# Finer completion counts for the FFN output tiles, a split tail for the last group's result and stores, and a later first-turn ScalarE copy of the x tile

A Trainium2 kernel in raw Bass, reviewed for correctness before it was run.

## The reference

~~~python
import numpy as np
import jax
import jax.numpy as jnp
def _softmax(x, axis=-1):
    return jax.nn.softmax(x, axis=axis)
def _gelu(x):
    return jax.nn.gelu(x, approximate=True)
def _silu(x):
    return jax.nn.silu(x)
def _sigmoid(x):
    return jax.nn.sigmoid(x)
def _layernorm(x, axis=-1, eps=1e-05):
    m = jnp.mean(x, axis=axis, keepdims=True)
    v = jnp.var(x, axis=axis, keepdims=True)
    return (x - m) / jnp.sqrt(v + eps)
def _scatter_add(tgt, idx, src, axis=0):
    return tgt.at[idx].add(src)
def _segment_sum(src, seg, n):
    return jax.ops.segment_sum(src, seg, n)
kernel_name = 'mk_flamingo_gated_d1_seqx_r4_81bc9b'
def setup_inputs(seed: int=0):
    np.random.seed(seed)
    _w = jnp.asarray
    def _rec_inputs():
        import jax
        import jax.numpy as jnp
        _rk = jax.random.key(seed)
        x = 7.22e-05 + 1 * jax.random.normal(jax.random.fold_in(_rk, 1), (4, 1024, 256), jnp.float32)
        _lenS = 1024 - jax.random.randint(jax.random.fold_in(_rk, 7), (4,), 0, max(1, 1024 // 4) + 1, jnp.int32)
        _lenS2 = 154 - jax.random.randint(jax.random.fold_in(_rk, 8), (4,), 0, max(1, 154 // 4) + 1, jnp.int32)
        _ctx_1024P = jax.random.normal(jax.random.fold_in(_rk, 11), (4, 16, 256), jnp.float32)
        _ctx_1024c = jax.random.dirichlet(jax.random.fold_in(_rk, 511), 0.3 * jnp.ones((16,), jnp.float32), (4, 154))
        _ctx_1024t = jnp.einsum('bsk,bkd->bsd', _ctx_1024c, _ctx_1024P)
        _ctx_1024t = _ctx_1024t * jax.lax.rsqrt(jnp.mean(jnp.square(_ctx_1024t)) + 1e-12) * 0.953939
        ctx_1024 = 2.81802e-05 + 1.00001 * (_ctx_1024t + 0.3 * jax.random.normal(jax.random.fold_in(_rk, 611), (4, 154, 256), jnp.float32))
        _g = jax.random.normal(jax.random.fold_in(_rk, 9001), (2, 1), jnp.float32)
        _g = jnp.sign(_g) * jnp.maximum(jnp.abs(_g), 1.0) + (_g == 0) * 1.0
        g_xattn = _g[0]
        g_ffn = _g[1]
        return (x, ctx_1024, g_xattn, g_ffn)
    x, ctx_1024, g_xattn, g_ffn = _rec_inputs()
    def _L0_xattn_setup():
        import jax, jax.numpy as jnp
        import numpy as np
        B, T, S, D = (4, 512, 1024, 256)
        TOP_K = 32
        def _read(query, mem_state, top_k, Wq, bq, Wk, bk, Wv, bv, Wo, bo):
            b, t, d = query.shape
            s = mem_state.shape[1]
            scale = 1.0 / np.sqrt(d)
            q = query @ Wq.T + bq
            k = mem_state @ Wk.T + bk
            v = mem_state @ Wv.T + bv
            scores = jnp.einsum('btd,bsd->bts', q, k) * scale
            if top_k < s:
                vals, idx = jax.lax.top_k(scores, top_k)
                b_ix = jnp.arange(b)[:, None, None]
                t_ix = jnp.arange(t)[None, :, None]
                masked = jnp.full_like(scores, -jnp.inf)
                scores = masked.at[b_ix, t_ix, idx].set(vals)
            attn = jax.nn.softmax(scores, axis=-1)
            ctx = jnp.einsum('bts,bsd->btd', attn, v)
            return ctx @ Wo.T + bo
        key = jax.random.key(seed)
        ks = jax.random.split(key, 12)
        std = 0.02
        inp = {'query': jax.random.normal(ks[0], (B, T, D), dtype=jnp.float32), 'mem_state': jax.random.normal(ks[1], (B, S, D), dtype=jnp.float32), 'top_k': TOP_K, 'Wq': jax.random.normal(ks[2], (D, D), dtype=jnp.float32) * std, 'bq': jnp.zeros((D,), dtype=jnp.float32), 'Wk': jax.random.normal(ks[3], (D, D), dtype=jnp.float32) * std, 'bk': jnp.zeros((D,), dtype=jnp.float32), 'Wv': jax.random.normal(ks[4], (D, D), dtype=jnp.float32) * std, 'bv': jnp.zeros((D,), dtype=jnp.float32), 'Wo': jax.random.normal(ks[5], (D, D), dtype=jnp.float32) * std, 'bo': jnp.zeros((D,), dtype=jnp.float32)}
        return inp
    _L0_xattn_all = _L0_xattn_setup()
    _L0_xattn_in = {k: v for k, v in _L0_xattn_all.items() if k in ('Wq', 'bq', 'Wk', 'bk', 'Wv', 'bv', 'Wo', 'bo')}
    del _L0_xattn_all
    def _L0_ffn_setup():
        import jax, jax.numpy as jnp
        import numpy as np
        HIDDEN = 256
        INTER = 1024
        key = jax.random.key(seed)
        k1, k2, k3, k4, k5 = jax.random.split(key, 5)
        hidden_states = jax.random.normal(k1, (4, 512, HIDDEN), dtype=jnp.float32)
        W1 = jax.random.normal(k2, (HIDDEN, INTER), dtype=jnp.float32) * (1.0 / np.sqrt(HIDDEN))
        b1 = jax.random.normal(k3, (INTER,), dtype=jnp.float32) * 0.02
        W2 = jax.random.normal(k4, (INTER, HIDDEN), dtype=jnp.float32) * (1.0 / np.sqrt(INTER))
        b2 = jax.random.normal(k5, (HIDDEN,), dtype=jnp.float32) * 0.02
        return {'hidden_states': hidden_states, 'W1': W1, 'b1': b1, 'W2': W2, 'b2': b2}
    _L0_ffn_all = _L0_ffn_setup()
    _L0_ffn_in = {k: v for k, v in _L0_ffn_all.items() if k in ('W1', 'b1', 'W2', 'b2')}
    del _L0_ffn_all
    return {'x': x, 'ctx_1024': ctx_1024, 'g_xattn': g_xattn, 'g_ffn': g_ffn, 'L0_xattn_Wq': _L0_xattn_in['Wq'], 'L0_xattn_bq': _L0_xattn_in['bq'], 'L0_xattn_Wk': _L0_xattn_in['Wk'], 'L0_xattn_bk': _L0_xattn_in['bk'], 'L0_xattn_Wv': _L0_xattn_in['Wv'], 'L0_xattn_bv': _L0_xattn_in['bv'], 'L0_xattn_Wo': _L0_xattn_in['Wo'], 'L0_xattn_bo': _L0_xattn_in['bo'], 'L0_ffn_W1': _L0_ffn_in['W1'], 'L0_ffn_b1': _L0_ffn_in['b1'], 'L0_ffn_W2': _L0_ffn_in['W2'], 'L0_ffn_b2': _L0_ffn_in['b2']}
def reference(x, ctx_1024, g_xattn, g_ffn, L0_xattn_Wq, L0_xattn_bq, L0_xattn_Wk, L0_xattn_bk, L0_xattn_Wv, L0_xattn_bv, L0_xattn_Wo, L0_xattn_bo, L0_ffn_W1, L0_ffn_b1, L0_ffn_W2, L0_ffn_b2):
    import jax
    import jax.numpy as jnp
    def _L0_xattn_ref(query, mem_state, top_k, Wq, bq, Wk, bk, Wv, bv, Wo, bo):
        import jax, jax.numpy as jnp
        import numpy as np
        B, T, S, D = (4, 512, 1024, 256)
        TOP_K = 32
        def _read(query, mem_state, top_k, Wq, bq, Wk, bk, Wv, bv, Wo, bo):
            b, t, d = query.shape
            s = mem_state.shape[1]
            scale = 1.0 / np.sqrt(d)
            q = query @ Wq.T + bq
            k = mem_state @ Wk.T + bk
            v = mem_state @ Wv.T + bv
            scores = jnp.einsum('btd,bsd->bts', q, k) * scale
            if top_k < s:
                vals, idx = jax.lax.top_k(scores, top_k)
                b_ix = jnp.arange(b)[:, None, None]
                t_ix = jnp.arange(t)[None, :, None]
                masked = jnp.full_like(scores, -jnp.inf)
                scores = masked.at[b_ix, t_ix, idx].set(vals)
            attn = jax.nn.softmax(scores, axis=-1)
            ctx = jnp.einsum('bts,bsd->btd', attn, v)
            return ctx @ Wo.T + bo
        return _read(query, mem_state, top_k, Wq, bq, Wk, bk, Wv, bv, Wo, bo)
    def _L0_ffn_ref(hidden_states, W1, b1, W2, b2):
        import jax, jax.numpy as jnp
        import numpy as np
        HIDDEN = 256
        INTER = 1024
        h = jax.nn.relu(jnp.einsum('bsh,hi->bsi', hidden_states, W1) + b1)
        return jnp.einsum('bsi,ih->bsh', h, W2) + b2
    x = x + jnp.tanh(g_xattn[0]) * _L0_xattn_ref(_layernorm(x, axis=-1), ctx_1024, 32, L0_xattn_Wq, L0_xattn_bq, L0_xattn_Wk, L0_xattn_bk, L0_xattn_Wv, L0_xattn_bv, L0_xattn_Wo, L0_xattn_bo)
    x = x + jnp.tanh(g_ffn[0]) * _L0_ffn_ref(_layernorm(x, axis=-1), L0_ffn_W1, L0_ffn_b1, L0_ffn_W2, L0_ffn_b2)
    return x
_drawn_inputs = setup_inputs
def setup_inputs(seed=0):
    import zlib
    import numpy as np
    out = dict(_drawn_inputs(seed))
    spreads = {'L0_xattn_bq': (0.0, 0.727),
     'L0_xattn_bk': (0.0, 0.8),
     'L0_xattn_bv': (0.0, 0.306),
     'L0_xattn_bo': (0.0, 0.1)}
    factors = {'L0_ffn_b1': 5.14, 'L0_ffn_b2': 3.7}
    for name, (base, spread) in spreads.items():
        noise = np.random.default_rng([zlib.crc32(name.encode()), seed]).standard_normal(out[name].shape)
        drawn = base * np.exp(spread * noise) if base else spread * noise
        out[name] = jnp.asarray(drawn.astype(out[name].dtype))
    for name, factor in factors.items():
        out[name] = (out[name] * factor).astype(out[name].dtype)
    return out
~~~

## The kernel before

This version passed the check below.

Parts that the change does not touch are left out, as marked.

~~~python
import concourse.bass as bass
from concourse import mybir
from contextlib import ExitStack
B, T, S, D, F = 4, 1024, 154, 256, 1024
P = 128
TILES = 4
GROUP = TILES * P
GROUPS = B * T // GROUP
PER_BATCH = T // GROUP
KD = D // P
KF = F // P
HID_RING = 4
SR = S - P
TOPK = 32
ROUNDS = TOPK // 8
STEPS = 4 * ROUNDS + 1
SCALE = float(D) ** -0.5
EPS = 1e-5
WARM_UPS = 8
TAKEN = -3.4e38
PIECES = [(0, S), (S, B * S)]
def gated_block(nc, x, x_t, w_k, w_q, ctx_t, w_vo, small, w1, w2, out):
    f32, f32r = mybir.dt.float32, mybir.dt.float32r
    ALU, ACT = mybir.AluOpType, mybir.ActivationFunctionType
    stack = ExitStack()
    with stack:
        def sb(name, shape, dt=f32):
            return stack.enter_context(nc.sbuf_tensor(name, shape, dt))
        def bank(name):
            return stack.enter_context(nc.psum_tensor(name, [P, 512], f32))
        def sem(name):
            return stack.enter_context(nc.semaphore(name))
        with ExitStack() as early:
            def sb_early(name, shape, dt=f32):
                return early.enter_context(nc.sbuf_tensor(name, shape, dt))
# ... lines 36 to 107 left out
        sc_ps = [bank("sc_ps0"), bank("sc_ps1")]
        y_ps = [bank("y_ps0"), bank("y_ps1")]
        last_z_ps = z_ps + sc_ps
        k_ps = [z_ps, [y_ps[1], tr_ps[1]]]
        key_ps = [tr_ps, z_ps]
        k_loaded, q_loaded, vo_loaded, small_loaded = sem("k_loaded"), sem("q_loaded"), sem("vo_loaded"), sem("small_loaded")
# ... lines 114 to 126 left out
        vals_ps_made, vals_copied = sem("vals_ps_made"), sem("vals_copied")
        first_biased, others_biased = sem("first_biased"), sem("others_biased")
        vals_hi_made, vals_lo_made = sem("vals_hi_made"), sem("vals_lo_made")
        rest_moved = sem("rest_moved")
        w1_hi_made, w2_hi_made, b2_made = sem("w1_hi_made"), sem("w2_hi_made"), sem("b2_made")
        w1_lo_made, w2_lo_made = sem("w1_lo_made"), sem("w2_lo_made")
        stats1_step, norm1_step = sem("stats1_step"), sem("norm1_step")
        xt_hi_made, xt_lo_made = sem("xt_hi_made"), sem("xt_lo_made")
        first_xt_hi_made, first_xt_lo_made = sem("first_xt_hi_made"), sem("first_xt_lo_made")
        scores_made, scaled_part, scaled_made = sem("scores_made"), sem("scaled_part"), sem("scaled_made")
        topk_step, probs_made = sem("topk_step"), sem("probs_made")
        picked_made, rest_copied, inv_made = sem("picked_made"), sem("rest_copied"), sem("inv_made")
        pt_ps_made, pt_hi_made, pt_lo_made, att_made = sem("pt_ps_made"), sem("pt_hi_made"), sem("pt_lo_made"), sem("att_made")
        x2_made, stats2_step, norm2_step, x2n_made = sem("x2_made"), sem("stats2_step"), sem("norm2_step"), sem("x2n_made")
        x2nt_ps_made, x2nt_hi_made, x2nt_lo_made = sem("x2nt_ps_made"), sem("x2nt_hi_made"), sem("x2nt_lo_made")
        z_made, hid_made, hid_hi_made = sem("z_made"), sem("hid_made"), sem("hid_hi_made")
        hid_lo_made, last_lo_made = sem("hid_lo_made"), sem("last_lo_made")
        x2b_made, ffn_made, y_made, y_stored = sem("x2b_made"), sem("ffn_made"), sem("y_made"), sem("y_stored")
        vector_waited, pool_waited = sem("vector_waited"), sem("pool_waited")
        def above_zero(count):
            return not isinstance(count, int) or count > 0
        def apart(eng, waited, index):
            if not isinstance(index, int):
                eng.sem_inc(waited, 1)
        def sweep(eng, turn):
            turn(None, None, 0)
            turn(0, None, 1)
            turn(1, 0, 2)
            with eng.Fori(2, GROUPS - 1) as i:
                turn(i, i - 1, i + 1)
            turn(GROUPS - 1, GROUPS - 2, None)
            turn(None, GROUPS - 1, None)
        block = stack.enter_context(nc.Block())
        @block.sync
        def _(sp):
            def load_xt(i):
                if isinstance(i, int) and i == 1:
                    sp.wait_ge(first_xt_lo_made, 2)
                else:
                    sp.wait_ge(xt_lo_made, i - 1)
                sp.dma_start(xt_in[:], x_t[bass.ds(i, 1)].rearrange("a p k n -> p (a k) n")).then_inc(xt_loaded, 16)
            def load_x(i):
                sp.wait_ge(x_loaded, 16 * i)
                sp.dma_start(x_all[:, bass.ds(i, 1), :], x[bass.ds(i, 1)].rearrange("a p n -> p a n")).then_inc(x_loaded, 16)
            def store(i):
                for p in range(2):
                    cols = slice(2 * p * D, 2 * (p + 1) * D)
                    sp.wait_ge(y_made, 2 * i + p + 1)
                    sp.dma_start(out[bass.ds(i, 1), :, cols].rearrange("a p n -> p a n"),
                                 y[:, 2 * p:2 * p + 2, :].rearrange("p j d -> p (j d)").unsqueeze(1)).then_inc(y_stored, 16)
            sp.dma_start(wk_in[:], w_k).then_inc(k_loaded, 16)
            sp.dma_start(wq_in[:], w_q).then_inc(q_loaded, 16)
            sp.dma_start(x_all[:, 0, :], x[0]).then_inc(x_loaded, 16)
            sp.dma_start(xt_in[:], x_t[0]).then_inc(xt_loaded, 16)
            sp.dma_start(wvo_in[:], w_vo).then_inc(vo_loaded, 16)
            sp.dma_start(small_in[:], small).then_inc(small_loaded, 16)
            sp.dma_start(ctx_in[:, :, S:B * S], ctx_t[:, :, S:B * S]).then_inc(ctx_loaded[1], 16)
            sp.dma_start(w1_in[:], w1).then_inc(w1_loaded, 16)
            load_xt(1)
            sp.dma_start(w2_in[:], w2).then_inc(w2_loaded, 16)
            load_x(1)
            load_x(2)
            load_xt(2)
            sp.wait_ge(others_biased, 1)
            for b in range(1, B):
                for r in range(3):
                    sp.dma_start(stacked[32 * r:32 * (r + 1), b - 1, :], values[32 * (b - 1):32 * b, B + 1, :]).then_inc(rest_moved, 16)
            load_x(3)
            load_xt(3)
            store(0)
            with sp.Fori(4, GROUPS) as i:
                load_x(i)
                load_xt(i)
                store(i - 3)
            with sp.Fori(GROUPS - 3, GROUPS) as i:
                store(i)
            sp.wait_ge(y_stored, 2 * 16 * GROUPS)
        @block.tensor
        def _(pe):
            mm = pe.matmul
            def warm_up():
                pe.wait_ge(vector_zeroed, 1)
                for _ in range(WARM_UPS):
                    mm(y_ps[0][:, 0:P], ones[:], ones[:], start=True, stop=True)
            def project_keys(h, m):
                lo, hi = PIECES[h]
                if h == 0 and m == 0:
                    pe.wait_ge(k_loaded, 16)
                if m == 0:
                    pe.wait_ge(ctx_loaded[h], 16)
                for k in range(KD):
                    last = mm(k_ps[h][m][:, 0:hi - lo], wk_t[:, k, m * P:(m + 1) * P], ctx_in[:, k, lo:hi],
                              start=k == 0, stop=k == KD - 1)
                last.then_inc(k_proj_ps_made, 1)
            def fold_keys(h, m):
# ... lines 222 to 231 left out
            def bias_scores(h):
# ... lines 233 to 237 left out
                for k in range(KD):
                    last = mm(y_ps[1][:, 0:hi - lo], bq_wide[:, k, :], k_proj[:, k, lo:hi], start=k == 0, stop=k == KD - 1)
                last.then_inc(sbias_ps_made, 1)
            def fold_values(m):
# ... lines 242 to 245 left out
            def fold_value_bias():
                pe.wait_ge(wide_made, 2)
                for k in range(KD):
                    last = mm(y_ps[0][:, 0:D], bv_wide[:, k, :], wo_t[:, k, :], start=k == 0, stop=k == KD - 1)
                last.then_inc(wvo_ps_made, 1)
            def values_of(n):
# ... lines 252 to 294 left out
            def attend(a, p):
                pe.wait_ge(pt_lo_made, 4 * a + 2 * p + 2)
                if p == 0:
                    pe.wait_ge(vals_lo_made, 2 if isinstance(a, int) and a < PER_BATCH else 4)
                    if above_zero(2 * (a - 1)):
                        pe.wait_ge(y_made, 2 * (a - 1))
                else:
                    pe.wait_ge(x2_made, TILES * a + 2)
# ... lines 303 to 320 left out
            def ffn_in(g, c, banks):
                if c == 0:
                    pe.wait_ge(x2nt_lo_made, 2 * g + 2)
                if above_zero(KF * g + c - len(banks) + 1):
                    pe.wait_ge(hid_made, KF * g + c - len(banks) + 1)
                dst = banks[c % len(banks)]
                cols = slice(c * P, (c + 1) * P)
                for k in range(KD):
                    mm(dst[:], w1_hi[:, k, cols], x2nt_hi[:, k, :], start=k == 0, stop=False)
                    mm(dst[:], w1_hi[:, k, cols], x2nt_lo[:, k, :], start=False, stop=False)
                    last = mm(dst[:], w1_lo[:, k, cols], x2nt_hi[:, k, :], start=False, stop=k == KD - 1)
                last.then_inc(z_made, 1)
            def ffn_out(a, g, j):
                dst = y_ps[1 - j // 2][:, (j % 2) * D:(j % 2 + 1) * D]
                rows = slice(j * P, (j + 1) * P)
                if j == 0:
                    if isinstance(g, int) and g == 0:
                        pe.wait_ge(w2_lo_made, 1)
                    if above_zero(2 * g - 1):
                        pe.wait_ge(y_made, 2 * g - 1)
                    pe.wait_ge(hid_hi_made, KF * g + KF - 1)
                if j == 2:
                    pe.wait_ge(x2_made, TILES * (g + 1 if a is None else a + 1))
                    if above_zero(2 * g):
                        pe.wait_ge(y_made, 2 * g)
                for c in range(KF):
                    if j == 0 and c == KF - 1:
                        pe.wait_ge(hid_hi_made, KF * g + KF)
                    mm(dst, hid_hi[:, c, rows], w2_hi[:, c, :], start=c == 0, stop=False)
                    mm(dst, hid_hi[:, c, rows], w2_lo[:, c, :], start=False, stop=False)
                for c in range(KF):
                    if j == 0 and c == 0:
                        pe.wait_ge(hid_lo_made, (KF - 1) * (g + 1))
                    if j == 0 and c == KF - 1:
                        pe.wait_ge(last_lo_made, g + 1)
                    last = mm(dst, hid_lo[:, c, rows], w2_hi[:, c, :], start=False, stop=c == KF - 1)
                if j % 2:
                    last.then_inc(ffn_made, 1)
            def first_turn():
                fold_values(0)
                fold_values(1)
                fold_value_bias()
                values_of(0)
                values_of(1)
                scores(0, 1)
                project_keys(1, 0)
                transpose_picked(0, 0)
                project_keys(1, 1)
                fold_keys(1, 0)
                attend(0, 0)
                fold_keys(1, 1)
                transpose_picked(0, 1)
                bias_scores(1)
                attend(0, 1)
                scores(1, 0)
                transpose_x2n(0, 0)
# ... lines 377 to 386 left out
            def turn(a, g, n):
                if a is None and g is None:
                    scores(n, 0)
                    return
# ... lines 391 to 394 left out
                ffn_in(g, 0, banks)
                if a is not None and above_zero(g):
                    scores(a, 1)
                ffn_in(g, 1, banks)
                ffn_in(g, 2, banks)
                if a is not None:
                    transpose_picked(a, 0)
                ffn_in(g, 3, banks)
                ffn_in(g, 4, banks)
                if a is not None:
                    attend(a, 0)
                ffn_in(g, 5, banks)
# ... lines 407 to 431 left out
        def _(act):
# ... lines 433 to 447 left out
            def copy_score_bias(h):
                lo, hi = PIECES[h]
                act.wait_ge(sbias_ps_made, h + 1)
                func(score_bias[:, lo:hi], y_ps[1][:, 0:hi - lo], ACT.Copy).then_inc(sbias_made, 1)
            def take_tanh():
                act.wait_ge(small_loaded, 16)
# ... lines 454 to 459 left out
            def scale_bv():
                act.wait_ge(wvo_ps_made, 3)
                func(vo_part[:, 0, :], y_ps[0][:, 0:D], ACT.Identity, scale=tanh_g[:, 0:1]).then_inc(bv_scaled, 1)
            def copy_values(n):
                act.wait_ge(vals_ps_made, n + 1)
# ... lines 465 to 480 left out
            def first_xt_to_hi(p):
                act.wait_ge(xt_loaded, 16)
                rows = slice(2 * p * P, 2 * (p + 1) * P)
                func(xt_hi[:, :, rows], xt_in[:, :, rows], ACT.Copy).then_inc(first_xt_hi_made, 1)
            def xt_to_hi(n):
                act.wait_ge(xt_loaded, 16 * (n + 1))
                act.wait_ge(scores_made, 2 * n)
# ... lines 488 to 502 left out
            def relu(g, c, banks):
# ... lines 504 to 506 left out
                elif c < HID_RING - 1 and above_zero(g):
                    act.wait_ge(hid_lo_made, (KF - 1) * (g - 1) + c + KF - HID_RING + 1)
                elif above_zero(g):
                    act.wait_ge(last_lo_made, g)
                func(hid_hi[:, c, :], banks[c % len(banks)][:], ACT.Relu, bias=b1[:, c:c + 1]).then_inc(hid_hi_made, 1)
                func(hid[:, c % HID_RING, :], banks[c % len(banks)][:], ACT.Relu, bias=b1[:, c:c + 1]).then_inc(hid_made, 1)
            def first_turn():
# ... lines 514 to 526 left out
                exps(0, 1)
                xt_to_hi(1)
                other_keys_to_hi(0)
                pt_to_hi(0, 1)
# ... lines 531 to 536 left out
                copy_values(4)
                x2nt_to_hi(0, 1)
                copy_values(5)
            def turn(a, g, n):
                if a is None and g is None:
                    copy_k(0, 0)
                    copy_k(0, 1)
                    first_xt_to_hi(0)
                    first_keys_to_hi()
                    first_xt_to_hi(1)
                    return
                if a is not None and g is None:
                    first_turn()
                    return
                if a is not None:
                    exps(a, 0)
                banks = last_z_ps if a is None else z_ps
                relu(g, 0, banks)
                if n is not None:
                    xt_to_hi(n)
                relu(g, 1, banks)
                relu(g, 2, banks)
                if a is not None:
                    pt_to_hi(a, 0)
                    exps(a, 1)
                for c in range(3, 6):
                    relu(g, c, banks)
                relu(g, 6, banks)
                if a is not None:
                    pt_to_hi(a, 1)
                relu(g, 7, banks)
                if isinstance(g, int) and g == 0:
                    other_values_to_hi()
                if a is not None:
                    x2nt_to_hi(a, 0)
                    x2nt_to_hi(a, 1)
            sweep(act, turn)
        @block.vector
        def _(dve):
            def prepare_keys():
                nc.vector.memset(ones[:], 1.0).then_inc(vector_zeroed, 1)
                dve.wait_ge(q_loaded, 16)
                for k in range(KD):
                    nc.vector.bn_stats(wq_stats[:, k, :], wq[:, k, :]).then_inc(wq_step, 1)
                for k in range(KD):
                    dve.wait_ge(wq_step, k + 1)
                    nc.vector.bn_aggr(wq_mean[:, k, :], wq_stats[:, k, :]).then_inc(wq_step, 1)
                for k in range(KD):
                    dve.wait_ge(wq_step, KD + k + 1)
                    nc.vector.tensor_scalar(wq[:, k, :], wq[:, k, :], wq_mean[:, k, 0:1], None, ALU.subtract).then_inc(wq_step, 1)
                dve.wait_ge(vector_zeroed, 1)
                for k in range(KD):
                    last = nc.vector.tensor_scalar(bq_wide[:, k, :], ones[:], bq[:, k, :], None, ALU.mult)
                last.then_inc(wide_made, 1)
            def first_keys_to_lo():
                for m in range(KD):
                    dve.wait_ge(keys_hi_made, m + 1)
                    nc.vector.tensor_tensor(keys[:, m, S:2 * S], tr_ps[m][:, 0:S], keys[:, m, 0:S], ALU.subtract).then_inc(keys_lo_made, 1)
            def widen_bv():
                dve.wait_ge(vo_loaded, 16)
                for k in range(KD):
                    last = nc.vector.tensor_scalar(bv_wide[:, k, :], ones[:], bv[:, k, :], None, ALU.mult)
                last.then_inc(wide_made, 1)
            def w2_to_lo():
                dve.wait_ge(w2_hi_made, 1)
                nc.vector.scalar_tensor_tensor(w2_lo[:], w2_in[:], tanh_g[:, 1:2], w2_hi[:], ALU.mult,
                                               ALU.subtract).then_inc(w2_lo_made, 1)
            def stats_x(n):
                dve.wait_ge(x_loaded, 16 * (n + 1))
                if above_zero(2 * n):
                    dve.wait_ge(norm1_step, 2 * n)
                apart(dve, vector_waited, n)
                for j in range(TILES):
                    rows = x_all[:, bass.ds(n, 1), j * D:(j + 1) * D].rearrange("p o d -> p (o d)")
                    nc.vector.bn_stats(stats1[:, j, :], rows).then_inc(stats1_step, 1)
                for j in range(TILES):
                    dve.wait_ge(stats1_step, 2 * TILES * n + j + 1)
                    apart(dve, vector_waited, n)
                    nc.vector.bn_aggr(mv1[:, j, :], stats1[:, j, :]).then_inc(stats1_step, 1)
            def first_xt_to_lo(p):
                dve.wait_ge(first_xt_hi_made, p + 1)
# ... lines 618 to 620 left out
            def scale_scores(a, p):
# ... lines 622 to 625 left out
                for t in range(2):
# ... lines 627 to 629 left out
                    nc.vector.scalar_tensor_tensor(score[:, j, :], sc_ps[t][:, S:2 * S], norm1[:, 1, j:j + 1],
                                                   score_bias[:, bass.ds(at, S)], ALU.mult, ALU.add).then_inc(scaled_part, 1)
                for t in range(2):
                    j = 2 * p + t
                    dve.wait_ge(scaled_part, TILES * a + j + 1)
                    apart(dve, vector_waited, a)
                    nc.vector.scalar_tensor_tensor(score[:, j, :], sc_ps[t][:, 0:S], norm1[:, 1, j:j + 1],
                                                   score[:, j, :], ALU.mult, ALU.add).then_inc(scaled_made, 1)
            def topk_round(a, p, r):
                done = (2 * a + p) * STEPS
                at = 0 if r == 0 else 4 * r + 1
                for t in range(2):
# ... lines 642 to 646 left out
                    apart(dve, vector_waited, a)
                    nc.vector.max(top[:, j, 8 * r:8 * r + 8], score[:, j, :] if r == 0 else left[:, j, :]).then_inc(topk_step, 1)
                if r == 0:
                    dve.wait_ge(topk_step, done + 2)
# ... lines 651 to 658 left out
            def pick(a, p):
                for t in range(2):
                    j = 2 * p + t
                    dve.wait_ge(topk_step, (2 * a + p) * STEPS + STEPS - 1 + t)
                    dve.wait_ge(probs_made, TILES * a + j + 1)
                    nc.vector.scalar_tensor_tensor(picked[:, j, 0:S], left[:, j, :], TAKEN, probs[:, j, :], ALU.is_equal, ALU.mult,
                                                   accum_out=denom[:, j:j + 1]).then_inc(picked_made, 1)
            def copy_rest(a, p):
                dve.wait_ge(picked_made, TILES * a + 2 * p + 2)
                if isinstance(a, int) and a == 0 and p == 0:
                    dve.wait_ge(pool_zeroed, 5)
                rest = picked[:, 2 * p:2 * p + 2, P:2 * P].rearrange("p j (r c) -> p j r c", c=32)
                nc.vector.tensor_copy(rest[:, :, 1:3, 0:SR], rest[:, :, 0:1, 0:SR].to_broadcast([P, 2, 2, SR])).then_inc(rest_copied, 1)
            def invert(a, p):
                dve.wait_ge(picked_made, TILES * a + 2 * p + 2)
                nc.vector.reciprocal(inv_denom[:, 2 * p:2 * p + 2], denom[:, 2 * p:2 * p + 2]).then_inc(inv_made, 1)
            def pt_to_lo(a, p):
                dve.wait_ge(pt_hi_made, 2 * a + p + 1)
                nc.vector.tensor_tensor(pt_lo[:], tr_ps[p][:, 0:2 * P], pt_hi[:, 0, :], ALU.subtract).then_inc(pt_lo_made, 1)
                nc.vector.tensor_tensor(pt_hi[32:64, 1, :], tr_ps[p][32:64, 2 * P:4 * P], pt_hi[32:64, 1, :],
                                        ALU.subtract).then_inc(pt_lo_made, 1)
            def residual(a, p):
                dve.wait_ge(att_made, 2 * a + p + 1)
                dve.wait_ge(inv_made, 2 * a + p + 1)
                if above_zero(2 * (a - 1) + p + 1):
                    dve.wait_ge(x2b_made, 2 * (a - 1) + p + 1)
                apart(dve, vector_waited, a)
                for t in range(2):
                    j = 2 * p + t
                    rows = x_all[:, bass.ds(a, 1), j * D:(j + 1) * D].rearrange("p o d -> p (o d)")
                    nc.vector.scalar_tensor_tensor(x2[:, j, :], y_ps[0][:, t * D:(t + 1) * D], inv_denom[:, j:j + 1], rows,
                                                   ALU.mult, ALU.add).then_inc(x2_made, 1)
                for t in range(2):
                    j = 2 * p + t
                    dve.wait_ge(x2_made, TILES * a + j + 1)
                    nc.vector.bn_stats(stats2[:, j, :], x2[:, j, :]).then_inc(stats2_step, 1)
                for t in range(2):
                    j = 2 * p + t
                    dve.wait_ge(stats2_step, 2 * TILES * a + 4 * p + t + 1)
                    apart(dve, vector_waited, a)
                    nc.vector.bn_aggr(mv2[:, j, :], stats2[:, j, :]).then_inc(stats2_step, 1)
            def x2nt_to_lo(a, p):
                dve.wait_ge(x2nt_hi_made, 2 * a + p + 1)
                cols = slice(2 * p * P, 2 * (p + 1) * P)
                nc.vector.tensor_tensor(x2nt_lo[:, :, cols], tr_ps[p][:].rearrange("p (k c) -> p k c", k=KD),
                                        x2nt_hi[:, :, cols], ALU.subtract).then_inc(x2nt_lo_made, 1)
            def last_hid_to_lo(g):
                dve.wait_ge(hid_hi_made, KF * g + KF)
                dve.wait_ge(hid_made, KF * g + KF)
                if above_zero(2 * g):
                    dve.wait_ge(ffn_made, 2 * g)
                nc.vector.tensor_tensor(hid_lo[:, KF - 1, :], hid[:, (KF - 1) % HID_RING, :], hid_hi[:, KF - 1, :],
                                        ALU.subtract).then_inc(last_lo_made, 1)
            def output(g, p):
                dve.wait_ge(ffn_made, 2 * g + p + 1)
                dve.wait_ge(x2b_made, 2 * g + 2)
                if above_zero(32 * g):
                    dve.wait_ge(y_stored, 32 * g)
                nc.vector.tensor_tensor(y[:, 2 * p:2 * p + 2, :], y_ps[1 - p][:].rearrange("p (j d) -> p j d", j=2),
                                        x2b[:, 2 * p:2 * p + 2, :], ALU.add).then_inc(y_made, 1)
            def first_turn():
                scale_scores(0, 0)
                for r in range(ROUNDS):
                    topk_round(0, 0, r)
                pick(0, 0)
                copy_rest(0, 0)
                invert(0, 0)
                scale_scores(0, 1)
                topk_round(0, 1, 0)
                pt_to_lo(0, 0)
                for r in range(1, ROUNDS):
                    topk_round(0, 1, r)
                pick(0, 1)
                copy_rest(0, 1)
                invert(0, 1)
                residual(0, 0)
                pt_to_lo(0, 1)
                stats_x(1)
                residual(0, 1)
                scale_scores(1, 0)
                x2nt_to_lo(0, 0)
                topk_round(1, 0, 0)
                x2nt_to_lo(0, 1)
                dve.wait_ge(sbias_made, 2)
            def turn(a, g, n):
                if a is None and g is None:
                    stats_x(n)
                    first_xt_to_lo(0)
                    first_keys_to_lo()
                    first_xt_to_lo(1)
                    widen_bv()
                    dve.wait_ge(sbias_made, 1)
                    return
                if a is not None and g is None:
                    first_turn()
                    return
                if a is not None and above_zero(g):
                    scale_scores(a, 0)
                    topk_round(a, 0, 0)
                if above_zero(g):
                    x2nt_to_lo(g, 1)
                if a is not None:
                    topk_round(a, 0, 1)
                    topk_round(a, 0, 2)
                if above_zero(g):
                    output(g - 1, 1)
                if a is not None:
                    topk_round(a, 0, 3)
                    pick(a, 0)
# ... lines 768 to 773 left out
                    topk_round(a, 1, 2)
                    topk_round(a, 1, 3)
                    pick(a, 1)
                    copy_rest(a, 1)
                    invert(a, 1)
                    if isinstance(g, int) and g == 0:
                        w2_to_lo()
                    residual(a, 0)
                    pt_to_lo(a, 1)
                last_hid_to_lo(g)
                if n is not None:
                    stats_x(n)
                if a is not None:
                    residual(a, 1)
                output(g, 0)
                if a is not None:
                    x2nt_to_lo(a, 0)
                else:
                    output(g, 1)
            prepare_keys()
            sweep(dve, turn)
        @block.gpsimd
        def _(pool):
            def prepare():
                nc.gpsimd.memset(ident[:], 0.0).then_inc(pool_zeroed, 1)
                nc.gpsimd.memset(first_rest[:], 0.0).then_inc(pool_zeroed, 1)
                nc.gpsimd.memset(other_rest[:], 0.0).then_inc(pool_zeroed, 1)
                nc.gpsimd.memset(neg_half[:], -0.5).then_inc(pool_zeroed, 1)
                nc.gpsimd.memset(picked[:], 0.0).then_inc(pool_zeroed, 1)
                pool.wait_ge(pool_zeroed, 5)
                nc.gpsimd.affine_select(out=ident[:], in_=ident[:], compare_op=ALU.not_equal, fill=1.0, base=0,
                                        pattern=[[-1, P]], channel_multiplier=1).then_inc(consts_made, 1)
            def stack_first_rest():
                pool.wait_ge(ctx_loaded[0], 16)
                for r in range(3):
                    for k in range(KD):
                        last = nc.gpsimd.tensor_copy(first_rest[:, k, 32 * r:32 * r + SR], ctx_in[:, k, P:S])
# ... lines 811 to 825 left out
            def add_value_bias():
                pool.wait_ge(bo_scaled, 1)
                pool.wait_ge(bv_scaled, 1)
                nc.gpsimd.tensor_tensor(vo_bias[:], vo_part[:, 0, :], vo_part[:, 1, :], ALU.add).then_inc(vo_bias_made, 1)
                pool.wait_ge(vo_bias_made, 1)
                pool.wait_ge(vals_copied, 2)
                wide = vo_bias[:].unsqueeze(1).to_broadcast([P, 2, D])
                nc.gpsimd.tensor_tensor(values[:, 0:2, :], values[:, 0:2, :], wide, ALU.add).then_inc(first_biased, 1)
            def bias_other_values():
                pool.wait_ge(vals_copied, B + 2)
                wide = vo_bias[:].unsqueeze(1).to_broadcast([P, B, D])
                nc.gpsimd.tensor_tensor(values[:, 2:B + 2, :], values[:, 2:B + 2, :], wide, ALU.add).then_inc(others_biased, 1)
            def first_values_to_lo():
                pool.wait_ge(vals_hi_made, 2)
# ... lines 840 to 862 left out
            def rstd_x(n):
                pool.wait_ge(stats1_step, 2 * TILES * (n + 1))
                if above_zero(TILES * n):
                    pool.wait_ge(scaled_made, TILES * n)
                apart(pool, pool_waited, n)
                nc.gpsimd.tensor_scalar(norm1[:, 0, :], mv1[:, :, 1], EPS, 1.0, ALU.add, ALU.mult).then_inc(norm1_step, 1)
                pool.wait_ge(norm1_step, 2 * n + 1)
                nc.gpsimd.tensor_tensor(norm1[:, 1, :], norm1[:, 0, :], neg_half[:], ALU.pow).then_inc(norm1_step, 1)
            def normalise_x2(a, p):
                cols = slice(2 * p, 2 * p + 2)
                pool.wait_ge(stats2_step, 2 * TILES * a + 4 * p + 4)
                apart(pool, pool_waited, a)
                nc.gpsimd.tensor_scalar(norm2[:, 0, cols], mv2[:, cols, 1], EPS, 1.0, ALU.add, ALU.mult).then_inc(norm2_step, 1)
                nc.gpsimd.tensor_scalar(norm2[:, 1, cols], mv2[:, cols, 0], -1.0, 0.0, ALU.mult, ALU.add).then_inc(norm2_step, 1)
                pool.wait_ge(norm2_step, 6 * a + 3 * p + 1)
                nc.gpsimd.tensor_tensor(norm2[:, 2, cols], norm2[:, 0, cols], neg_half[:, 0:2], ALU.pow).then_inc(norm2_step, 1)
                pool.wait_ge(norm2_step, 6 * a + 3 * p + 3)
                if above_zero(2 * (a - 1) + p + 1):
                    pool.wait_ge(x2nt_ps_made, 2 * (a - 1) + p + 1)
                apart(pool, pool_waited, a)
                for t in range(2):
                    j = 2 * p + t
                    nc.gpsimd.tensor_scalar(x2n[:, j, :], x2[:, j, :], norm2[:, 1, j:j + 1], norm2[:, 2, j:j + 1],
                                            ALU.add, ALU.mult).then_inc(x2n_made, 1)
            def add_b2(g, p):
                if above_zero(2 * (g - 1) + p + 1):
                    pool.wait_ge(y_made, 2 * (g - 1) + p + 1)
                pool.wait_ge(x2_made, TILES * g + 2 * p + 2)
                pair = slice(2 * p, 2 * p + 2)
                nc.gpsimd.tensor_tensor(x2b[:, pair, :], x2[:, pair, :], b2_pair[:], ALU.add).then_inc(x2b_made, 1)
            def hid_to_lo(g, c):
                pool.wait_ge(hid_hi_made, KF * g + c + 1)
                pool.wait_ge(hid_made, KF * g + c + 1)
                if above_zero(2 * g):
                    pool.wait_ge(ffn_made, 2 * g)
                nc.gpsimd.tensor_tensor(hid_lo[:, c, :], hid[:, c % HID_RING, :], hid_hi[:, c, :], ALU.subtract).then_inc(hid_lo_made, 1)
            def first_turn():
                place_other_rests()
                scale_b2()
                add_value_bias()
                w1_to_lo(0)
                first_values_to_lo()
                w1_to_lo(1)
                xt_to_lo(1)
                normalise_x2(0, 0)
                rstd_x(1)
                normalise_x2(0, 1)
                other_keys_to_lo()
                bias_other_values()
                add_b2(0, 0)
            def turn(a, g, n):
                if a is None and g is None:
                    rstd_x(n)
                    stack_first_rest()
                    scale_bo()
                    return
                if a is not None and g is None:
                    first_turn()
                    return
                add_b2(g, 1)
                for c in range(KF - 1):
                    hid_to_lo(g, c)
                if n is not None:
                    xt_to_lo(n)
                if a is not None:
                    normalise_x2(a, 0)
                if n is not None:
                    rstd_x(n)
                if a is not None:
                    normalise_x2(a, 1)
                    add_b2(a, 0)
                if isinstance(g, int) and g == 0:
                    other_values_to_lo()
            prepare()
            sweep(pool, turn)
def kernel(x, ctx_1024, g_xattn, g_ffn, L0_xattn_Wq, L0_xattn_bq, L0_xattn_Wk, L0_xattn_bk, L0_xattn_Wv, L0_xattn_bv,
           L0_xattn_Wo, L0_xattn_bo, L0_ffn_W1, L0_ffn_b1, L0_ffn_W2, L0_ffn_b2):
    import numpy as np
    import concourse.bacc as bacc
    from concourse.bass_utils import run_bass_kernel_spmd
    def by_partition(a):
# ... lines 944 to 965 left out
    args = [nc.dram_tensor(k, v.shape, mybir.dt.float32, kind="ExternalInput").ap() for k, v in arrays.items()]
    out = nc.dram_tensor("out", (GROUPS, P, TILES * D), mybir.dt.float32, kind="ExternalOutput").ap()
# ... lines 968 to 971 left out
~~~

## The change

The change shortens the kernel's tail. `ffn_out` now raises `ffn_made` once per 128-row tile, so in the last group the second half of the result can be added and stored tile by tile: tile 2 is finished by VectorE and sent to DRAM while TensorE still computes tile 3. A separate semaphore, `last_y_made`, carries those two steps to the store queue, and all other waits on `ffn_made` are rescaled from 2 to 4 counts per group. In the first FFN turn, ScalarE also takes `xt_to_hi` after six relus, so that the relus feed TensorE sooner.

~~~diff
--- before.py
+++ after.py
@@ -141,8 +141,9 @@
         x2nt_ps_made, x2nt_hi_made, x2nt_lo_made = sem("x2nt_ps_made"), sem("x2nt_hi_made"), sem("x2nt_lo_made")
         z_made, hid_made, hid_hi_made = sem("z_made"), sem("hid_made"), sem("hid_hi_made")
         hid_lo_made, last_lo_made = sem("hid_lo_made"), sem("last_lo_made")
         x2b_made, ffn_made, y_made, y_stored = sem("x2b_made"), sem("ffn_made"), sem("y_made"), sem("y_stored")
+        last_y_made = sem("last_y_made")
         vector_waited, pool_waited = sem("vector_waited"), sem("pool_waited")
         def above_zero(count):
             return not isinstance(count, int) or count > 0
         def apart(eng, waited, index):
@@ -167,14 +168,13 @@
                 sp.dma_start(xt_in[:], x_t[bass.ds(i, 1)].rearrange("a p k n -> p (a k) n")).then_inc(xt_loaded, 16)
             def load_x(i):
                 sp.wait_ge(x_loaded, 16 * i)
                 sp.dma_start(x_all[:, bass.ds(i, 1), :], x[bass.ds(i, 1)].rearrange("a p n -> p a n")).then_inc(x_loaded, 16)
-            def store(i):
-                for p in range(2):
-                    cols = slice(2 * p * D, 2 * (p + 1) * D)
-                    sp.wait_ge(y_made, 2 * i + p + 1)
-                    sp.dma_start(out[bass.ds(i, 1), :, cols].rearrange("a p n -> p a n"),
-                                 y[:, 2 * p:2 * p + 2, :].rearrange("p j d -> p (j d)").unsqueeze(1)).then_inc(y_stored, 16)
+            def store(i, p):
+                cols = slice(2 * p * D, 2 * (p + 1) * D)
+                sp.wait_ge(y_made, 2 * i + p + 1)
+                sp.dma_start(out[bass.ds(i, 1), :, cols].rearrange("a p n -> p a n"),
+                             y[:, 2 * p:2 * p + 2, :].rearrange("p j d -> p (j d)").unsqueeze(1)).then_inc(y_stored, 16)
             sp.dma_start(wk_in[:], w_k).then_inc(k_loaded, 16)
             sp.dma_start(wq_in[:], w_q).then_inc(q_loaded, 16)
             sp.dma_start(x_all[:, 0, :], x[0]).then_inc(x_loaded, 16)
             sp.dma_start(xt_in[:], x_t[0]).then_inc(xt_loaded, 16)
@@ -192,16 +192,23 @@
                 for r in range(3):
                     sp.dma_start(stacked[32 * r:32 * (r + 1), b - 1, :], values[32 * (b - 1):32 * b, B + 1, :]).then_inc(rest_moved, 16)
             load_x(3)
             load_xt(3)
-            store(0)
+            store(0, 0)
+            store(0, 1)
             with sp.Fori(4, GROUPS) as i:
                 load_x(i)
                 load_xt(i)
-                store(i - 3)
-            with sp.Fori(GROUPS - 3, GROUPS) as i:
-                store(i)
-            sp.wait_ge(y_stored, 2 * 16 * GROUPS)
+                store(i - 3, 0)
+                store(i - 3, 1)
+            with sp.Fori(GROUPS - 3, GROUPS - 1) as i:
+                store(i, 0)
+                store(i, 1)
+            store(GROUPS - 1, 0)
+            for t in range(2):
+                sp.wait_ge(last_y_made, t + 1)
+                sp.dma_start(out[GROUPS - 1, :, (2 + t) * D:(3 + t) * D], y[:, 2 + t, :]).then_inc(y_stored, 16)
+            sp.wait_ge(y_stored, 16 * (2 * GROUPS + 1))
         @block.tensor
         def _(pe):
             mm = pe.matmul
             def warm_up():
@@ -353,10 +360,9 @@
                         pe.wait_ge(hid_lo_made, (KF - 1) * (g + 1))
                     if j == 0 and c == KF - 1:
                         pe.wait_ge(last_lo_made, g + 1)
                     last = mm(dst, hid_lo[:, c, rows], w2_hi[:, c, :], start=False, stop=c == KF - 1)
-                if j % 2:
-                    last.then_inc(ffn_made, 1)
+                last.then_inc(ffn_made, 1)
             def first_turn():
                 fold_values(0)
                 fold_values(1)
                 fold_value_bias()
@@ -551,17 +557,19 @@
                 if a is not None:
                     exps(a, 0)
                 banks = last_z_ps if a is None else z_ps
                 relu(g, 0, banks)
-                if n is not None:
+                if n is not None and above_zero(g):
                     xt_to_hi(n)
                 relu(g, 1, banks)
                 relu(g, 2, banks)
                 if a is not None:
                     pt_to_hi(a, 0)
                     exps(a, 1)
                 for c in range(3, 6):
                     relu(g, c, banks)
+                if n is not None and not above_zero(g):
+                    xt_to_hi(n)
                 relu(g, 6, banks)
                 if a is not None:
                     pt_to_hi(a, 1)
                 relu(g, 7, banks)
@@ -704,14 +712,14 @@
                                         x2nt_hi[:, :, cols], ALU.subtract).then_inc(x2nt_lo_made, 1)
             def last_hid_to_lo(g):
                 dve.wait_ge(hid_hi_made, KF * g + KF)
                 dve.wait_ge(hid_made, KF * g + KF)
-                if above_zero(2 * g):
-                    dve.wait_ge(ffn_made, 2 * g)
+                if above_zero(TILES * g):
+                    dve.wait_ge(ffn_made, TILES * g)
                 nc.vector.tensor_tensor(hid_lo[:, KF - 1, :], hid[:, (KF - 1) % HID_RING, :], hid_hi[:, KF - 1, :],
                                         ALU.subtract).then_inc(last_lo_made, 1)
             def output(g, p):
-                dve.wait_ge(ffn_made, 2 * g + p + 1)
+                dve.wait_ge(ffn_made, TILES * g + 2 * p + 2)
                 dve.wait_ge(x2b_made, 2 * g + 2)
                 if above_zero(32 * g):
                     dve.wait_ge(y_stored, 32 * g)
                 nc.vector.tensor_tensor(y[:, 2 * p:2 * p + 2, :], y_ps[1 - p][:].rearrange("p (j d) -> p j d", j=2),
@@ -739,8 +747,15 @@
                 x2nt_to_lo(0, 0)
                 topk_round(1, 0, 0)
                 x2nt_to_lo(0, 1)
                 dve.wait_ge(sbias_made, 2)
+            def last_outputs():
+                g = GROUPS - 1
+                dve.wait_ge(x2b_made, 2 * g + 2)
+                dve.wait_ge(y_stored, 32 * g)
+                for t in range(2):
+                    dve.wait_ge(ffn_made, TILES * g + 2 + t + 1)
+                    nc.vector.tensor_tensor(y[:, 2 + t, :], y_ps[0][:, t * D:(t + 1) * D], x2b[:, 2 + t, :], ALU.add).then_inc(last_y_made, 1)
             def turn(a, g, n):
                 if a is None and g is None:
                     stats_x(n)
                     first_xt_to_lo(0)
@@ -788,9 +803,9 @@
                 output(g, 0)
                 if a is not None:
                     x2nt_to_lo(a, 0)
                 else:
-                    output(g, 1)
+                    last_outputs()
             prepare_keys()
             sweep(dve, turn)
         @block.gpsimd
         def _(pool):
@@ -892,10 +907,10 @@
                 nc.gpsimd.tensor_tensor(x2b[:, pair, :], x2[:, pair, :], b2_pair[:], ALU.add).then_inc(x2b_made, 1)
             def hid_to_lo(g, c):
                 pool.wait_ge(hid_hi_made, KF * g + c + 1)
                 pool.wait_ge(hid_made, KF * g + c + 1)
-                if above_zero(2 * g):
-                    pool.wait_ge(ffn_made, 2 * g)
+                if above_zero(TILES * g):
+                    pool.wait_ge(ffn_made, TILES * g)
                 nc.gpsimd.tensor_tensor(hid_lo[:, c, :], hid[:, c % HID_RING, :], hid_hi[:, c, :], ALU.subtract).then_inc(hid_lo_made, 1)
             def first_turn():
                 place_other_rests()
                 scale_b2()
~~~

## The check

The check is the build for the chip, then a run in the instruction-level simulator with its race detector on. The run must end, and the outputs must be finite and agree with the reference within bounds. The ways it can end:

A. it passes
B. a data race: two accesses to the same memory (SBUF, PSUM or DRAM) that nothing orders, a PSUM bank conflict among them
C. a semaphore race: a wait that different increments can meet, or an increment or clear that is not ordered with a wait and can change what the wait sees
D. deadlock or hang: instructions wait on each other for ever, whether the build finds the cycle, the simulator stops, or the run times out
E. NaN or inf turns up in an output or on the way
F. wrong values: finite, but they differ from the reference by more than the check allows
G. a read of memory that was never written or still holds another tile's data, or an access out of bounds
H. the build refuses the kernel: no space, an operand or instruction that the hardware rules do not allow, or a check of the builder such as low-precision accumulation
I. the chip stops the program with an error

## The review, before the run

Constants: GROUPS = 8, TILES = 4, KF = 8, D = 256.

**PSUM bank `y_ps[0]` in the last group (least trust).**
- `ffn_out` writes `y_ps[1 - j // 2][:, (j % 2) * D:(j % 2 + 1) * D]`. Tile 2 goes to columns 0:256 of `y_ps[0]` and tile 3 to columns 256:512.
- `bank` allocates `[P, 512]` fp32, which is 2 KiB per partition. Both halves therefore lie in one bank, on all four quadrants.
- Previously `ffn_made` rose only `if j % 2`, so every reader waited until both tiles of a bank were complete.
- `last_outputs` with t = 0 waits for `TILES * g + 2 + t + 1` = 31. That is met when j = 2 ends.
- It then reads `y_ps[0][:, 0:D]`. TensorE goes straight on to j = 3, since only `j == 0` and `j == 2` carry waits for the buffer. No semaphore from VectorE holds tile 3 back.
- Tile 3 is 24 matmuls of 256 columns, about 2.6 µs even at the warm one-pass rate. The VectorE read takes about 0.4 µs and starts as tile 3 starts, so overlap is practically certain.
- The bytes are disjoint and tile 2 is final, so the values would be right. The Trainium skill, "PSUM — Partial Sum Buffer", says that a TensorE write and a VectorE read in one bank and quadrant collide even at disjoint columns. It says to guard by bank × quadrant, not by address.
- The rest of the kernel keeps to that rule. `attend(a, 1)` waits for both `x2_made` counts, `output` reads a bank after both its tiles, and `x2nt_to_lo` waits for `x2nt_hi_made`. This read is the only visible exception.
- t = 1 waits for 32 and is safe.

**`ffn_made` counts.** There are now four per group.
- `output(g, 0)` waits for 4g+2 and `output(g, 1)` for 4g+4.
- `last_hid_to_lo` and `hid_to_lo` wait for 4g, which means all of group g-1 is done with `hid_lo`.
- All visible waits are rescaled. A stale wait in the omitted lines would be a risk, but none is visible.

**`y_made`.** The last group no longer makes its second count, so the final value is 15. The largest waits are 15 in `store(7, 0)` and 14 in `store(6, 1)`, in `ffn_out` at j = 2 and in `add_b2(7, 1)`. None is left short.

**`y_stored`.** Groups 0 to 6 give 14 × 16 = 224. `store(7, 0)` and two tile stores add 48, for 272 = `16 * (2 * GROUPS + 1)`. `last_outputs` waits for 224, a value `output(7, 0)` already required before `store(7, 0)` could be issued. No in-flight increment can stand in for a missing earlier store.

**SBUF `y`.** Tiles 2 and 3 are overwritten after 224, so `store(6, 1)` has landed. Each tile store waits for its own `last_y_made` count, which only VectorE raises, in order.

**Store loop.** Group 0 comes first, the first loop stores 1 to 4, `Fori(5, 7)` stores 5 and 6, and group 7 follows. Both sides of the tile DMA are `[P, D]`, and the columns match `(2 + t) * D`.

**Moved `xt_to_hi`.** It moves only for integer g = 0, in `turn(1, 0, 2)`. A loop variable makes `above_zero` true, so later turns keep the old place.
- It needs `xt_loaded` 48 and `scores_made` 4. Load 2 depends on the first turn's `xt_to_lo(1)`.
- The old position already required `scores_made` 4 before relu 1, so those scores cannot depend on later relus.
- GpSimd uses `xt_hi` only after its seven `hid_to_lo` calls. Those need relu 6, which does not wait on `xt_lo`. No cycle is visible.

**Numerics and reads.** The arithmetic is unchanged. `x2b` is complete through `x2b_made` 16. The start flag of tile 3 clears bits but not tile 2's data, as before.

A: 0.18, B: 0.75, C: 0.02, D: 0.02, E: 0.005, F: 0.01, G: 0.005, H: 0.005, I: 0.005

Forecast: B

## The result

The version failed with a data race.

~~~text
PsumBankConflict: PSUM bank conflict (core 0): DVE READ(y_ps0) and the earlier PE WRITE(y_ps0) both use PSUM bank 6, partitions 0-31, and nothing orders them: the earlier instruction is PE instruction #1577 and engine DVE is only synchronized with PE instructions through #1558. Two engines may not access one 2048-byte PSUM bank within the same 32-partition quadrant at the same time, reads included and whether or not their bytes overlap (here partitions 0-127 on PE and 0-127 on DVE): the bank is one single-ported RAM per partition and the hardware does not arbitrate. On trn2 the NEFF runs to completion and NRT reports TRAINIUM_NC_ERROR_TYPE_PSUM_COLLISION (NRT_EXEC_COMPLETED_WITH_ERR, code 1004), a colliding read can return corrupted data and a colliding Activation or DVE write is mostly dropped; measured for every pairing of a PE write, an Activation read or write and a DVE read or write in one block, clean across quadrants and across banks. Order the two with a semaphore wait, or put them on different banks. (neuron-cc's scheduler fences such pairs, in a pass concourse does not run; Tile serializes the accesses to each PSUM bank.)
Prior Instruction I-1226 :  PE Matmult out=[dt.float32@y_ps0_set+256:[[512, 128], [1, 256]]] in=[dt.float32r@w2_hi_set+512:[[2048, 128], [1, 256]], dt.float32r@hid_lo_set+1408:[[4096, 128], [1, 128]]] start_tensor_calc=False stop_tensor_calc=False tile_size=(128, 128) tile_position=(0, 0) 
Current Instruction I-2525 : DVE TensorTensor wait:S[ffn_made]>=31 out=[dt.float32@y_set+512:[[1024, 128], [1, 256]]] in=[dt.float32@y_ps0_set:[[512, 128], [1, 256]], dt.float32@x2b_set+512:[[1024, 128], [1, 256]]] op=AluOpType.add  update:S[last_y_made]++1
~~~

## The repair

A later version passed the same check. Against the failing version:

~~~diff
--- before.py
+++ after.py
@@ -332,19 +332,22 @@
                     pe.wait_ge(hid_made, KF * g + c - len(banks) + 1)
                 dst = banks[c % len(banks)]
                 cols = slice(c * P, (c + 1) * P)
                 for k in range(KD):
                     mm(dst[:], w1_hi[:, k, cols], x2nt_hi[:, k, :], start=k == 0, stop=False)
                     mm(dst[:], w1_hi[:, k, cols], x2nt_lo[:, k, :], start=False, stop=False)
                     last = mm(dst[:], w1_lo[:, k, cols], x2nt_hi[:, k, :], start=False, stop=k == KD - 1)
                 last.then_inc(z_made, 1)
             def ffn_out(a, g, j):
-                dst = y_ps[1 - j // 2][:, (j % 2) * D:(j % 2 + 1) * D]
+                if a is None and j == TILES - 1:
+                    dst = tr_ps[0][:, 0:D]
+                else:
+                    dst = y_ps[1 - j // 2][:, (j % 2) * D:(j % 2 + 1) * D]
                 rows = slice(j * P, (j + 1) * P)
                 if j == 0:
                     if isinstance(g, int) and g == 0:
                         pe.wait_ge(w2_lo_made, 1)
                     if above_zero(2 * g - 1):
                         pe.wait_ge(y_made, 2 * g - 1)
                     pe.wait_ge(hid_hi_made, KF * g + KF - 1)
                 if j == 2:
                     pe.wait_ge(x2_made, TILES * (g + 1 if a is None else a + 1))
@@ -748,19 +751,19 @@
                 topk_round(1, 0, 0)
                 x2nt_to_lo(0, 1)
                 dve.wait_ge(sbias_made, 2)
             def last_outputs():
                 g = GROUPS - 1
                 dve.wait_ge(x2b_made, 2 * g + 2)
                 dve.wait_ge(y_stored, 32 * g)
                 for t in range(2):
                     dve.wait_ge(ffn_made, TILES * g + 2 + t + 1)
-                    nc.vector.tensor_tensor(y[:, 2 + t, :], y_ps[0][:, t * D:(t + 1) * D], x2b[:, 2 + t, :], ALU.add).then_inc(last_y_made, 1)
+                    nc.vector.tensor_tensor(y[:, 2 + t, :], (y_ps[0], tr_ps[0])[t][:, 0:D], x2b[:, 2 + t, :], ALU.add).then_inc(last_y_made, 1)
             def turn(a, g, n):
                 if a is None and g is None:
                     stats_x(n)
                     first_xt_to_lo(0)
                     first_keys_to_lo()
                     first_xt_to_lo(1)
                     widen_bv()
                     dve.wait_ge(sbias_made, 1)
                     return
~~~

## Which parts matter

Each of these was run through the same check:

- only the part of the repair at lines 341 to 341 (from `dst = y_ps[1 - j // 2][:, (j % 2) * D:(j % 2 + 1) * D]`) of the failing version: gave wrong values ("output 0 (4, 1024, 256): relative error 1.139e-01 (under 2e-2 is asked for); farthest at (3, 715, 192): 3.7896809577941895 for 0.312206506729126")
- only the part of the repair at lines 757 to 757 (from `nc.vector.tensor_tensor(y[:, 2 + t, :], y_ps[0][:, t * D:(t + 1) * D],`) of the failing version: failed with a data race, as before

## Why

**The fault.** The change makes `last.then_inc(ffn_made, 1)` unconditional, so the semaphore rises after each tile. `last_outputs` then reads after one tile of a bank that holds two.

The destination stays `dst = y_ps[1 - j // 2][:, (j % 2) * D:(j % 2 + 1) * D]`. For j = 2 that is columns 0:256 of `y_ps[0]`, and for j = 3 columns 256:512. A `[P, 512]` fp32 tensor is 2048 bytes per partition, so both tiles lie in one PSUM bank, on all four quadrants.

**Order of events in the last group, g = 7.**
- Seven groups give 28 counts of `ffn_made`. Tiles 0, 1 and 2 of group 7 bring it to 31.
- VectorE, at t = 0, waits for `TILES * g + 2 + t + 1` = 31. It then reads `y_ps[0][:, 0:D]`.
- TensorE goes on to tile 3. The buffer waits in `ffn_out` stand under `if j == 0:` and `if j == 2:`, so nothing makes j = 3 wait for that read.

**The message agrees.** The VectorE instruction shows `wait:S[ffn_made]>=31`. The matmul writes `y_ps0_set+256`, which is tile 3. Its operands are at `w2_hi_set+512` (c = 2) and `hid_lo_set+1408` = 2 · 512 + 3 · 128 (c = 2, j = 3).

In code order each tile issues 16 matmuls with `hid_hi`, then 8 with `hid_lo`. This one is therefore the 19th of tile 3. Since 1577 − 19 = 1558, the last TensorE instruction known to VectorE fits tile 2's final matmul, if tiles 2 and 3 are issued back to back. The calls themselves are in lines left out.

The bytes are disjoint, and tile 2 is final by then. What conflicts is the bank and quadrant.

**The repair.** In the last turn (`if a is None and j == TILES - 1:`) tile 3 goes to `tr_ps[0][:, 0:D]`. VectorE reads `(y_ps[0], tr_ps[0])[t][:, 0:D]`. The two partial runs separate the parts:
- The destination change alone gives wrong values and no race. Moving tile 3 out of `y_ps[0]` is what removes the conflict. VectorE then still takes tile 3 from columns 256:512 of `y_ps[0]`, which tile 3 no longer writes. The farthest error, row 715 of batch 3, is row 203 = 4 · 50 + 3 of group 7. That is tile 3 if the host only reshapes the output, which is left out.
- The read change alone fails with the race as before, because tile 3 still writes the bank that VectorE reads at t = 0.

Both parts are needed, and together they are a cure: the overlapping accesses now use different banks. Reusing `tr_ps[0]` is ordered as well. Group 7's `ffn_in` waits for `x2nt_lo_made` at 2 · 7 + 2 = 16, so VectorE's reads of the transposes are over. Each of those waited for `x2nt_hi_made`, so ScalarE's reads are over too (its copies are in lines left out).

The rescaled `ffn_made` waits, the split stores, `last_y_made` and the moved `xt_to_hi` are untouched by the repair and have no part in the fault.

**Not settled.** The message names one conflicting matmul. It does not show how many others overlapped the read. Making t = 0 wait for 32 should also remove the conflict, at the cost of the overlap (not run).

## On a chip

Yes, if the two accesses overlap in time. The Trainium skill, "PSUM — Partial Sum Buffer", and the tool message both say that a TensorE write and a VectorE read in one bank and quadrant at the same time collide even on disjoint columns: the run ends with error 1004, and the read can return wrong data. This kernel was not run on a chip, so whether the two accesses would meet there rests on the code, where nothing holds tile 3's matmuls back.

## The review in hindsight

The review was right in both letter and cause. The deciding step was to map the tiles onto storage: "Both halves therefore lie in one bank, on all four quadrants." It then computed the new wait as 31 and looked for anything that holds tile 3 back, noting that "only `j == 0` and `j == 2` carry waits for the buffer."

It did not stop at "The bytes are disjoint and tile 2 is final", which is true but does not answer a rule about banks.

Its estimate of 2.6 µs against 0.4 µs was support only. The tool's objection rests on the missing order, and the matmul it names is the 19th of tile 3, not one at the tile's start. This does not weaken the argument.

Of the other parts that it closed, the `ffn_made` rescaling, the `y_stored` total of 272 and the moved `xt_to_hi` are unchanged in the version that passed.

## What to carry to other kernels

When a completion count is made finer so that a consumer can start earlier, check what else shares the PSUM bank and quadrant with the piece now released. A wait that proves the data final does not prove that the producer has left the bank. If the producer continues in the same bank and quadrant, one way out is to move its next piece to another bank and the matching read with it; then check that every other access to that bank by another engine, read or write, earlier or later, is ordered with the moved piece. Here either half of that repair alone still failed.
